# A change to a kernel

A Trainium2 kernel in raw Bass. Each change is traced through the code before it is run; then its result is given, and at the end why.

## The inputs

From the reference program:

~~~python
kernel_name = 'mk_macaron_d1_jaxref_r4_59a0f5'
~~~

The reference program's inputs, by name, type and shape:

~~~text
L0_attn_x: float32 [8, 1024, 256]
L0_attn_W: float32 [256, 256]
L0_attn_k_norm_w: float32 [16]
L0_attn_o_norm_w: float32 [256]
L0_attn_o_norm_b: float32 [256]
L0_attn_eta_raw: float32 [16]
L0_attn_lam_logit: float32 [16]
L0_ffn_wf: float32 [256, 256]
L0_ffn_uf: float32 [256, 256]
L0_ffn_bf: float32 [256]
L0_ffn_wi: float32 [256, 256]
L0_ffn_ui: float32 [256, 256]
L0_ffn_bi: float32 [256]
L0_ffn_wc: float32 [256, 256]
L0_ffn_uc: float32 [256, 256]
L0_ffn_bc: float32 [256]
L0_ffn_wo: float32 [256, 256]
L0_ffn_uo: float32 [256, 256]
L0_ffn_bo: float32 [256]
L0_ffn_in_c: float32 [256]
~~~

## The kernel

This version passes the check below. Parts that the changes do not touch are left out, as marked.

~~~python
from contextlib import ExitStack
import concourse.bass as bass
from concourse import mybir
F32 = mybir.dt.float32
I32 = mybir.dt.int32
ALU = mybir.AluOpType
ACT = mybir.ActivationFunctionType
AX = mybir.AxisListType
P = 128
B, L, D, H = 8, 1024, 256, 16
HD = D // H
KT = D // P
NB = L // P
C = 16
# ... lines 15 to 21 left out
WF, WI, WC, WO, WS, UF, UI, UC, UO = range(9)
class Link:
    def __init__(self, eng, sem, base):
        self.eng, self.sem, self.at = eng, sem, base
# ... lines 26 to 35 left out
def rsqrt(eng, link, y, x, a, src, eps, scale, ops):
    for k in ops:
        if k == 0:
            ins = eng.tensor_scalar(x, src, scale, eps, ALU.mult, ALU.add)
        elif k == 1:
            ins = eng.tensor_scalar(y.bitcast(I32), x.bitcast(I32), -0.5, MAGIC, ALU.mult, ALU.add)
        elif k % 3 == 2:
            ins = eng.tensor_tensor(a, y, y, ALU.mult)
        elif k % 3 == 0:
# ... lines 45 to 50 left out
class LayerNorm:
# ... lines 52 to 71 left out
    def apply(self, act, n, dst, src, tiles):
        act.wait_ge(self.found, (n + 1) * LN_OPS)
        for b in tiles:
            act.activation(dst[:, b, :], src[:, b, :], ACT.Identity, bias=self.nm[:, b:b + 1],
                           scale=self.rs[:, b:b + 1]).then_inc(self.applied, 1)
class Block:
    def __init__(self, n):
        self.n, self.p = n, n % 2
        self.real = 0 <= n < NB
        self.reuses = n >= 2
        self.landed = 16 * (n // 2 + 1)
        self.quarters_landed = 4 * self.landed
    def ahead(self, d):
        return Block(self.n + d)
def wait_pos(eng, sem, value):
    if value > 0:
        eng.wait_ge(sem, value)
# ... lines 89 to 103 stand in the diff
TILE = 8
SOLO = 6
JOIN = TILE * SOLO
FIRST_HOP = JOIN + 1
SECOND = TILE * NB
AT_POST = TILE
END = SECOND + TILE * NB + 3
# ... lines 111 to 116 stand in the diff
    table, counts, turn, behind_hop, ahead_of_hop = {}, [0] * 8, {}, {}, {}
    last_hop = None
    def put(bank, *key):
        table[key] = (bank, counts[bank])
        counts[bank] += 1
        if bank >= 4:
            behind_hop[key] = last_hop
    def singles(banks, *keys):
        for key in keys:
            k = turn.get(banks, 0)
            put(banks[k % len(banks)], *key)
            turn[banks] = k + 1
    def pairs(banks, *keys):
        for key in keys:
            for par in range(2):
                put(banks[par], *key, par)
# ... lines 133 to 139 stand in the diff
        elif name == "al":
            singles((4, 5), ("al", n))
        elif name in ("v01", "v23"):
            singles((4, 5), *four("v", n, (0, 1) if name == "v01" else (2, 3)))
        elif name in GRAMS:
            pairs((6, 7), ("g", n, int(name[1])))
        elif name in UNITS:
            m = int(name[2])
            put(6 + m % 2, "ta", n, m)
    singles((4, 5), *four("fr1", 0))
    for b in range(SOLO):
# ... lines 151 to 167 stand in the diff
        n = b - NB
        if t == 0 and n < NB:
            singles((4, 5) if i == JOIN else (2,), *four(*(("fr1", b) if n < 0 else ("fr2", n)), (2, 3)))
# ... lines 171 to 183 stand in the diff
def build(nc, x, weights, cols, rows, lanes, out):
    ctx = ExitStack()
    with ctx:
        def sb(name, shape):
# ... lines 188 to 190 left out
        x1_d = nc.dram_tensor("x1_scratch", (NB, P, B, D), F32).ap()
        xs_d = nc.dram_tensor("xs_scratch", (CHUNKS, P, LS * 32), F32).ap()
        kg_d = nc.dram_tensor("kg_scratch", (NB, P, 2 * P * HD), F32).ap()
        e_d = nc.dram_tensor("e_scratch", (2, P, P * HD), F32).ap()
        alpha_d = nc.dram_tensor("alpha_scratch", (NB, P, P), F32).ap()
# ... lines 196 to 218 left out
        rms = sb("rms", [P, P])
        BD = B * D
# ... lines 221 to 252 left out
        bank = [Bank(k, ps[k], sem) for k in range(8)]
        FILL, BEHIND_HOP, AHEAD_OF_HOP = fill_table()
        z_done = sem("p2_z_done")
        def refill(pe, *key):
            k, o = FILL[key]
            wait_pos(pe, bank[k].read, o)
            if BEHIND_HOP.get(key) is not None:
                pe.wait_ge(z_done, SETS * min(BEHIND_HOP[key] + 1, HOPS - 1))
            return bank[k]
        def filled(eng, *key):
            k, o = FILL[key]
            eng.wait_ge(bank[k].full, o + 1)
            return bank[k]
        def emptied(eng, *key):
            k, o = FILL[key]
            eng.wait_ge(bank[k].read, o + 1)
# ... lines 269 to 271 left out
        GATES = [(w, u, j * D + m * P, m) for w, u, j in ((WF, UF, 0), (WI, UI, 1)) for m in range(KT)]
        CAND = [(WC, UC, m * P, m) for m in range(KT)]
        XMM = [(0, w, col, m, k) for w, _, col, m in GATES for k in range(KT)] + \
# ... lines 275 to 277 left out
        NX, FI = len(XMM), len(GATES) * KT
        class Ffn:
            def __init__(self, tag, fr, ct, hs, solo, stats, xnT):
# ... lines 281 to 286 left out
                self.h_full = sem(f"{tag}_h_full")
# ... lines 288 to 290 left out
            def g_b(self, b):
                return [ps[2], ps[3]] if b.n < self.solo else [ps[1]]
            def h_b(self, b):
# ... lines 294 to 296 left out
            def pe_front(self, pe, b, fills):
                for j in fills:
                    r, k = j // 2, j % 2
                    pe.wait_ge(self.ln.applied, 8 * b.n + 4 * r + 4)
                    dst = refill(pe, self.fr, b.n, j)
                    for e in range(4):
                        mm = pe.transpose(dst.ps[:, e * P:(e + 1) * P], xn[:, 4 * r + e, k * P:(k + 1) * P], ident)
                    mm.then_inc(dst.full, 1)
            def act_front(self, act, b, fills):
                for j in fills:
                    r, k = j // 2, j % 2
                    if j in (0, 2):
                        wait_pos(act, self.h_full, 4 * (b.n - len(self.xnT)) + 2 + j)
# ... lines 310 to 312 left out
            def act_apply(self, act, b, tiles):
                if b.n > 0:
                    filled(act, self.fr, b.n - 1, 3)
                self.ln.apply(act, b.n, xn, xt[b.p], tiles)
            def pe_step(self, pe, b, t, lo=0, hi=2 * NX):
                fi_b, g_b = self.fi_b(b), self.g_b(b)
                turns = len(fi_b)
                banks = (fi_b[t % turns], g_b[t % turns])
                full = (self.fi_full, self.g_full)
                for x in range(lo, hi):
                    if t == 0 and x >= NX:
                        break
                    g, w, col, m, k = (XMM + CMM)[x]
                    if x == 0:
                        if t in (0, 4):
                            emptied(pe, self.fr, b.n, t // 2)
                            emptied(pe, self.fr, b.n, t // 2 + 1)
                        if t < turns:
                            wait_pos(pe, self.h_read, 5 * (b.n - 1) + self.freed(b, t))
                        else:
                            pe.wait_ge(self.fi_read, 8 * b.n + t - turns + 1)
                    if x == FI and t > 0:
                        wait_pos(pe, self.g_read, 8 * b.n + t - turns + 1)
                    if x == NX:
                        pe.wait_ge(self.c_done, 8 * b.n + t)
                    rhs = self.xnT[b.n % len(self.xnT)][:, k, t, :] if x < NX else cst[:, k * P:(k + 1) * P]
                    mm = pe.matmul(banks[g][:, col:col + P], wt[:, w, k, m * P:(m + 1) * P], rhs,
                                   start=(x in (0, FI)), stop=(k == KT - 1 and (t == 0 or x >= NX)),
                                   skip_group_check=True)
                    last = x + (NX if t == 0 else 0)
                    if last in (NX + FI - 1, 2 * NX - 1):
                        mm.then_inc(full[g], 1)
            def act_step(self, act, b, t, parts=(0, 1)):
                q = t % 2
                fi_b, g_b = self.fi_b(b), self.g_b(b)
                fi, gb = fi_b[t % len(fi_b)], g_b[t % len(g_b)]
                bias = bias0 if t == 0 else colv
                if 0 in parts:
# ... lines 351 to 358 left out
                if 1 in parts:
# ... lines 360 to 364 left out
            def dve_step(self, dve, b, t, parts=(0, 1)):
                q = t % 2
                if 0 in parts:
# ... lines 368 to 376 left out
                if 1 in parts:
# ... lines 378 to 381 left out
            def pe_cterm(self, pe, b):
                pe.wait_ge(self.c_done, 8 * b.n + 8)
                dst = refill(pe, self.ct, b.n)
                for k in range(KT):
# ... lines 386 to 404 stand in the diff
                dve.tensor_tensor(cterm, src.ps[:, 0:D], rowv[:, 0, :], ALU.add).then_inc(src.read, 1)
            def dve_h(self, dve, b, j):
                dve.wait_ge(self.h_full, 4 * b.n + j + 1)
                emptied(dve, self.ct, b.n)
                wait_pos(dve, self.x_done, 4 * b.n + j + 1 - len(self.hs))
                dve.tensor_tensor(self.hs[j % len(self.hs)], self.h_b(b)[j].rearrange("p (e d) -> p e d", e=2),
                                  cterm.unsqueeze(1).to_broadcast([P, 2, D]), ALU.add).then_inc(self.h_read, 2 if j == 0 else 1)
            def act_h(self, act, b, j):
                act.wait_ge(self.h_read, 5 * b.n + j + 2)
                h = self.hs[j % len(self.hs)]
                act.activation(h, h, ACT.Tanh).then_inc(self.h_act, 1)
            def dve_x(self, dve, b, j):
                dve.wait_ge(self.h_act, 4 * b.n + j + 1)
                v = xt[b.p][:, 2 * j:2 * j + 2, :]
                dve.scalar_tensor_tensor(out=v, in0=self.hs[j % len(self.hs)], scalar=0.5, in1=v,
                                         op0=ALU.mult, op1=ALU.add).then_inc(self.x_done, 1)
        ff = Ffn("f1", "fr1", "ct1", hs, SOLO, stats_buf[0], [cols_of(io[:, BD:2 * BD])])
        x_out = by_turns("p1_x_out")
        kg_out, xs_stored, alpha_out = sem("p1_kg_out"), sem("p1_xs_stored"), sem("p1_alpha_out")
        ln2 = LayerNorm(stats_buf[1], "p1_ln2", sem)
        sq_done, ms_done, key_done, kg_done, halves, g_half, solved = (
            sem(f"p1_{k}") for k in ("sq_done", "ms_done", "key_done", "kg_done", "halves", "g_half", "solved"))
        KEY_OPS, KG_OPS = 2, 4
        MS_OPS = 1 + RSQRT_OPS
        SOLVE = 2 + 2 * (C - 2)
# ... lines 430 to 441 left out
        def gram_of(f, par):
            gh, pp = f // 2, f % 2
            v = gram.rearrange("p (g r e) i -> p g r e i", r=4, e=2)
            return v[:, 8 * gh:8 * gh + 8, 2 * pp + par, :, :]
        def fills_of(name):
            return (0, 1) if name.endswith("01") else (2, 3)
# ... lines 448 to 456 stand in the diff
                ff.ln.stats_bn(dve, n, xt[b.p], bn_buf[3])
            elif name == "lc1":
                ff.ln.coefficients_bn(dve, n, bn_buf[3])
            elif name == "sums":
                dve.wait_ge(sq_done, n + 1)
                wait_pos(dve, key_done, KEY_OPS * n)
                link(dve.tensor_reduce(rms, by_head(key_half), AX.X, ALU.add))
            elif name == "rms":
# ... lines 465 to 467 left out
                rsqrt(dve, link, rms, rms_x, rms_a, rms, RMS_EPS, 1.0 / HD, range(RSQRT_OPS))
            elif name == "key":
# ... lines 470 to 472 left out
                dve.tensor_tensor(by_head(key_rows), by_head(key_rows), rms.unsqueeze(2).to_broadcast([P, P, HD]), ALU.mult).then_inc(key_done, 1)
            elif name == "keys":
                dve.wait_ge(key_done, KEY_OPS * n + 1)
                if n >= 2:
                    filled(dve, "ta", n - 2, 6)
                    filled(dve, "ta", n - 2, 7)
                dve.tensor_tensor(kv_of(n).rearrange("p (b h) w -> p b h w", h=H)[:, :, :, 0:HD], key_rows.rearrange("p (b h d) -> p b h d", h=H, d=HD),
# ... lines 480 to 487 stand in the diff
                    filled(dve, "g", n, 1, 0)
                    filled(dve, "g", n, 1, 1)
                for e in range(2):
                    dve.tensor_scalar(keyTm[:, e, :, :], keyT[:, 8 * gh:8 * gh + 8, :], w_mask[:, e:e + 1], None, ALU.mult).then_inc(halves, 1)
            elif name in GRAMS:
                f = int(name[1])
                for par in range(2):
                    dve.wait_ge(g_half, 8 * n + 2 * f + par + 1)
                    src = filled(dve, "g", n, f, par)
                    dve.scalar_tensor_tensor(out=gram_of(f, par),
                                             in0=src.ps.rearrange("p (g e i) -> p g e i", e=2, i=2 * C)[:, :, :, C:2 * C],
                                             scalar=mask[:, 1:2], in1=gram_of(f, par),
                                             op0=ALU.mult, op1=ALU.add).then_inc(src.read, 1)
        def prep_pool(pool, n, name):
            if name == "keys":
                wait_pos(pool, kg_out, 64 * n)
                pool.wait_ge(key_done, KEY_OPS * n + 1)
                for r in range(KG_OPS):
                    pool.tensor_tensor(kg_rows.rearrange("p (b h w) -> p b h w", h=H, w=2 * HD)[:, 2 * r:2 * r + 2, :, 0:HD],
# ... lines 507 to 512 stand in the diff
                else:
                    pe.wait_ge(ln2.applied, 8 * n + 8)
                for j in pair_of(name):
                    r, k = j // 2, j % 2
                    dst = refill(pe, "lt", n, j)
                    for e in range(4):
                        mm = pe.transpose(dst.ps[:, e * P:(e + 1) * P], xn2[:, 4 * r + e, k * P:(k + 1) * P], ident)
                    mm.then_inc(dst.full, 1)
            elif name in ("v01", "v23"):
                for j in fills_of(name):
                    if j == 0:
                        emptied(pe, "lt", n, 2)
                        emptied(pe, "lt", n, 3)
                    dst = refill(pe, "v", n, j)
                    for e in range(2):
                        for k in range(KT):
                            mm = pe.matmul(dst.ps[:, e * D:(e + 1) * D], xn2T[:, k, 2 * j + e, :], wt[:, WS, k, :],
                                           start=(e == 0 and k == 0), stop=(k == KT - 1), skip_group_check=True)
                    mm.then_inc(dst.full, 1)
            elif name in ("kt0", "kt1"):
                if name == "kt0":
                    pe.wait_ge(key_done, KEY_OPS * n + 1)
                for j in pair_of(name):
                    dst = refill(pe, "kt", n, j)
                    for e in range(4):
# ... lines 538 to 550 stand in the diff
                        tok = slice(32 * q, 32 * q + 32)
# ... lines 552 to 561 stand in the diff
                ln2.apply(act, n, xn2, xt[b.p], range(8))
            elif name in ("ap0", "ap1"):
                ff.act_apply(act, b, range(4 * int(name[2]), 4 * int(name[2]) + 4))
            elif name in ("lt0", "lt1"):
# ... lines 566 to 569 left out
            elif name == "square":
                act.activation(key_half, key_rows, ACT.Square).then_inc(sq_done, 1)
            elif name in ("v01", "v23"):
                for j in fills_of(name):
                    src = filled(act, "v", n, j)
                    if j == 0 and n >= 2:
                        filled(act, "ta", n - 2, 6)
                        filled(act, "ta", n - 2, 7)
                    act.copy(kv_of(n)[:, 32 * j:32 * j + 32, HD:2 * HD], by_head(src.ps)).then_inc(src.read, 1)
            elif name in ("kt0", "kt1"):
                for j in pair_of(name):
                    src = filled(act, "kt", n, j)
                    act.copy(keyT[:, 4 * j:4 * j + 4, :], src.ps.rearrange("p (g t) -> p g t", t=P)).then_inc(src.read, 1)
            elif name in GRAMS:
# ... lines 584 to 587 left out
                for par in range(2):
                    src = filled(act, "g", n, f, par)
                    act.activation(gram_of(f, par), src.ps.rearrange("p (g e i) -> p g e i", e=2, i=2 * C)[:, :, :, 0:C],
                                   ACT.Copy, scale=mask[:, 0:1]).then_inc(g_half, 1)
        INV = {"inv1": range(C - 2, 10, -1), "inv2": range(10, 4, -1), "inv3": range(4, 0, -1)}
# ... lines 593 to 596 left out
        def xs_of(m):
            kh, par = m // 2 % 2, m % 2
            return xs_rows[:, par, 16 * kh:16 * kh + 16, :]
        def solve_dve(dve, n, name):
            base = n * SOLVE
            if name in ("gt0", "gt1"):
# ... lines 603 to 608 left out
            if name == "gt1":
                link = Link(dve, solved, base)
                emptied(dve, "gt", n, 2)
                emptied(dve, "gt", n, 3)
# ... lines 613 to 615 left out
            for m in INV.get(name, ()):
                link = Link(dve, solved, base + 2 + 2 * (C - 2 - m))
# ... lines 618 to 624 left out
            if name in ("tt0", "tt1"):
                if n > 0:
                    filled(dve, "ta", n - 1, 6)
                    filled(dve, "ta", n - 1, 7)
                for j in pair_of(name)[1:]:
                    src = filled(dve, "tt", n, j)
# ... lines 631 to 637 stand in the diff
                dve.tensor_scalar(xs_of(m), src.ps.rearrange("p (k t) -> p k t", t=32), w_x, None, ALU.mult).then_inc(src.read, 1)
        def solve_act(act, n, name):
            if name == "al":
                src = filled(act, "al", n)
                wait_pos(act, alpha_out, 16 * n)
                act.copy(alpha[:, 2, :], src.ps[:, 0:P]).then_inc(src.read, 1)
            if name in ("tt0", "tt1"):
                if n > 0:
                    filled(act, "ta", n - 1, 6)
                    filled(act, "ta", n - 1, 7)
                for j in pair_of(name)[:1]:
                    src = filled(act, "tt", n, j)
# ... lines 650 to 656 stand in the diff
                act.activation(xs_of(m), src.ps.rearrange("p (k t) -> p k t", t=32), ACT.Copy, scale=w_x).then_inc(src.read, 1)
        def solve_pe(pe, n, name):
            if name in ("gt0", "gt1"):
                emptied(pe, "g", n, 3, 0)
                emptied(pe, "g", n, 3, 1)
                v = gram.rearrange("p l i -> p i l")
                for j in pair_of(name):
                    dst = refill(pe, "gt", n, j)
                    for e in range(4):
                        mm = pe.transpose(dst.ps[:, e * P:(e + 1) * P], v[:, 4 * j + e, :], ident)
                    mm.then_inc(dst.full, 1)
            if name == "al":
                pe.wait_ge(solved, n * SOLVE + 1)
                dst = refill(pe, "al", n)
                pe.transpose(dst.ps[:, 0:P], alpha_l, ident).then_inc(dst.full, 1)
            if name in ("tt0", "tt1"):
                pe.wait_ge(solved, (n + 1) * SOLVE)
                v = inv.rearrange("p (t i) -> p i t", i=C)
                for j in pair_of(name):
                    dst = refill(pe, "tt", n, j)
# ... lines 677 to 700 stand in the diff
            for behind, name in names:
                if 0 <= b.n - behind < NB:
                    prep(eng, b.n - behind, name)
                    solve(eng, b.n - behind, name)
        def nothing(eng, n, name):
# ... lines 706 to 710 left out
        def load_x(sp, b, quarters):
            for j in quarters:
                sp.wait_ge(ln2.applied, 8 * (b.n - 2) + 2 * j + 2)
                sp.wait_ge(x_out[b.p], b.ahead(-2).quarters_landed)
                sp.dma_start(xt[b.p][:, 2 * j:2 * j + 2, :], x_v[b.n][:, 2 * j:2 * j + 2, :]).then_inc(x_in[b.p], 16)
        def store_kg(sp, b, quarters):
            for j in quarters:
                part = slice(j * 2 * BD // 4, (j + 1) * 2 * BD // 4)
                sp.wait_ge(kg_done, KG_OPS * b.n + j + 1)
                sp.dma_start(kg_d[b.n][:, part], kg_rows[:, part]).then_inc(kg_out, 16)
        def store_alpha(sp, b):
            emptied(sp, "al", b.n)
            sp.dma_start(alpha_d[b.n], alpha[:, 2, :]).then_inc(alpha_out, 16)
        def store_xs(sp, b, qp):
            for m in range(4 * qp, 4 * qp + 4):
                emptied(sp, "ta", b.n, m)
            for r in range(2):
                sp.dma_start(xs_d[Q * b.n + 2 * qp + r], xs_out[:, r * C * LS * 2:(r + 1) * C * LS * 2]).then_inc(xs_stored, 16)
        def transfers(sp, b, t):
            prep, solve, stored = b.ahead(-1), b.ahead(-2), b.ahead(-3)
            if t in (0, 4) and stored.real:
                store_xs(sp, stored, t // 4)
            if t in (0, 1) and prep.real:
                store_x1(sp, prep, (2 * t, 2 * t + 1))
            if t in (2, 3) and prep.real and prep.ahead(2).real:
                load_x(sp, prep.ahead(2), (2 * t - 4, 2 * t - 3))
            if t == 3 and solve.real:
                store_alpha(sp, solve)
            if t in (6, 7) and prep.real:
                store_kg(sp, prep, (2 * t - 12, 2 * t - 11))
        def first_sp(sp):
            for b in blocks(SOLO):
                for t in range(TILE):
                    wait_pos(sp, ff.c_done, 8 * b.n + t)
                    transfers(sp, b, t)
# ... lines 746 to 760 stand in the diff
                ff.dve_x(dve, b, 0)
# ... lines 762 to 805 stand in the diff
                 0, stats_buf[2], [cols_of(io[:, BD:2 * BD]), cols_of(late[:, 0:BD])])
        ln3 = LayerNorm(stats_buf[3], "p2_ln", sem)
        E_BANK = ps[3]
        S_BANKS = psum[:, 4 * 512:8 * 512].rearrange("p (k w) -> p k w", w=SETS * HD)
# ... lines 810 to 831 left out
        def hop_states_pe(pe, s):
            j, a = divmod(s, 2)
            if s == 0:
                pe.wait_ge(ff.h_read, 5 * SOLO)
# ... lines 836 to 838 left out
            for kk in range(8):
                for g in range(Q):
                    k = 8 * g + kk
                    mm = pe.matmul(E_BANK[32 * g:32 * g + 32, 64 * kk:64 * kk + 64], xs_cols[:, k, C * a:C * a + 2 * C], zbd[:, k, :],
                                   start=True, stop=True, skip_group_check=True)
            mm.then_inc(ks_full, 1)
        def hop_update_pe(pe, s):
# ... lines 846 to 848 left out
            for k in range(4, 8):
                wait_pos(pe, bank[k].read, AHEAD_OF_HOP[s][k])
            pe.wait_ge(e_done, s + 1)
            pe.wait_ge(kg_in[a], 64 * (j + 1))
            for kk in range(8):
                for g in range(Q):
                    k = 8 * g + kk
                    mm = pe.matmul(S_BANKS[:, k, :], kgb[32 * g:32 * g + 32, a, P * kk:P * kk + P], es[a][32 * g:32 * g + 32, 64 * kk:64 * kk + 64],
                                   start=True, stop=True, skip_group_check=True)
            mm.then_inc(kte_full, 1)
# ... lines 859 to 893 left out
        def post_dve(dve, i):
            b, u = post_of(i)
            if b is None:
# ... lines 897 to 907 left out
            elif u == 2:
                ln3.coefficients_bn(dve, n, bn_buf[1])
            elif u == 5:
# ... lines 911 to 913 left out
        def post_act(act, i, half):
            b, u = post_of(i)
            if b is None:
                return
            tiles = range(4 * half, 4 * half + 4)
            if u == 3:
                ln3.apply(act, b.n, xn, xn, tiles)
            elif u == 6:
                fg.ln.apply(act, b.n, xn, xt[b.p], tiles)
        def post_pool(pool, i):
            b, u = post_of(i)
            if b is None:
# ... lines 926 to 937 left out
        def step_of(i):
            b, t = divmod(i, TILE)
            if b < NB:
                return ff, Block(b), t
            return (fg, Block(b - NB), t) if b < 2 * NB else (None, None, t)
        def ending(i):
            b, t = divmod(i, TILE)
            if t != 0 or i == JOIN or b > 2 * NB:
                return None, None
            return (ff, Block(b - 1)) if b <= NB else (fg, Block(b - 1 - NB))
        def starting(i):
            f, b, t = step_of(i + 1)
            return (f, b) if f is not None and t == 0 else (None, None)
        def period_of(i, part):
            b, t = divmod(i, TILE)
            return Block(b), PERIOD[t][part]
        def second_pe(pe):
            for i in range(JOIN, END):
# ... lines 956 to 958 left out
                new, nxt = starting(i)
                if s is not None:
                    hop_states_pe(pe, s)
                for r in range(2):
                    if done is not None:
                        old.pe_h(pe, done, 2 + r)
                    if t == 0 and f is not None and r == 0:
                        f.pe_front(pe, b, (2,))
                if i == SECOND:
                    pe.wait_ge(ff.h_read, 5 * NB)
                if f is not None:
                    f.pe_step(pe, b, t, *((0, NX) if t == 0 else (NX, NX + FI)))
                if t == 0 and f is not None:
                    f.pe_front(pe, b, (3,))
                if s is not None:
# ... lines 974 to 993 stand in the diff
                f, b, t = step_of(i)
                s = hop_at(i)
                old, done = ending(i)
                new, nxt = starting(i)
                if s is not None:
                    hop_act(act, s)
                post_act(act, i, 0)
                if t == 0 and f is not None:
                    if i == SECOND:
                        act.wait_ge(ff.h_full, 4 * NB)
                    f.act_front(act, b, (2,))
                if f is not None:
                    f.act_step(act, b, t, (0,))
                    if t == 0:
                        f.act_front(act, b, (3,))
                if s is not None:
# ... lines 1010 to 1034 stand in the diff
        def second_dve(dve):
            for i in range(JOIN, END):
                f, b, t = step_of(i)
                s = hop_at(i)
                old, done = ending(i)
                if i == SECOND + TILE:
                    dve.wait_ge(kg_out, 64 * NB)
                if done is not None:
                    for j in (2, 3):
                        if old is ff:
                            ff.dve_x(dve, done, j - 2)
                        old.dve_h(dve, done, j)
                if f is not None:
                    f.dve_step(dve, b, t, (0,))
                if s is not None:
# ... lines 1050 to 1073 stand in the diff
                load_kg(sp, s)
            for i in range(JOIN, END):
                b, t = divmod(i, TILE)
                s = hop_at(i)
                cur, u = post_of(i)
                if u == 0:
# ... lines 1080 to 1082 left out
                    if n == 0:
                        filled(sp, "fr1", NB - 1, 3)
                    else:
                        filled(sp, "fr2", n - 1, 3)
# ... lines 1087 to 1090 left out
                if s is not None:
# ... lines 1092 to 1095 left out
                prep = Block(b - 1)
                transfers(sp, Block(b), t)
                if t == 1 and prep.real and not prep.ahead(2).real:
                    sp.wait_ge(ln2.applied, 8 * (prep.n + 1))
                    sp.wait_ge(x_out[prep.p], prep.quarters_landed)
                    sp.dma_start(xt[prep.p], x1_d[prep.n + 2 - NB]).then_inc(x1_in[prep.p], 16)
                n = b - 1 - NB
# ... lines 1103 to 1105 left out
                if t == 2 and n >= 0 and n + 2 < NB:
                    sp.wait_ge(o_out[n % 2], Block(n).landed)
                    sp.dma_start(xt[n % 2], x1_d[n + 2]).then_inc(x1_in[n % 2], 16)
            for p in range(2):
                sp.wait_ge(o_out[p], 16 * (NB // 2))
# ... lines 1111 to 1113 left out
        def tables_dve(dve, t):
# ... lines 1115 to 1132 left out
            elif t == 1:
# ... lines 1134 to 1185 left out
        def tables_pe(pe):
            dst = refill(pe, "tab", 0)
            pe.wait_ge(cs, TAB_OPS)
            for k in range(3):
                mm = pe.transpose(dst.ps[:, k * P:(k + 1) * P], spread3[k], ident)
            mm.then_inc(dst.full, 1)
        with nc.Block() as block:
# ... lines 1193 to 1216 left out
            def _(pe):
                pe.wait_ge(w_in, 16 * 9)
                pe.wait_ge(v_in, 48)
                for g, u in enumerate((UF, UI, UC)):
                    for m in range(KT):
                        for k in range(KT):
                            mm = pe.matmul(ps[0][:, g * KT + m:g * KT + m + 1], wt[:, u, k, m * P:(m + 1) * P],
                                           colv[:, 3, k:k + 1], start=(k == 0), stop=(k == KT - 1))
                mm.then_inc(cu, 1)
# ... lines 1226 to 1280 left out
~~~

## The check

Each version is built for the chip and then run in the instruction-level simulator with its race detector on. The run must end, and the outputs must be finite and agree with the reference within bounds. A version can fail by a data race, a semaphore race, a deadlock, NaN or inf, wrong values, a read of memory that it has not written, or a refusal by the build. The simulator fills memory that was never written with NaN and refuses most reads of bytes that still belong to an earlier tile.

## Change 1, to the kernel above

~~~diff
--- before.py
+++ after.py
@@ -89,15 +89,15 @@
 class Bank:
     def __init__(self, k, ps, sem):
         self.ps, self.full, self.read = ps, sem(f"bank{k}_full"), sem(f"bank{k}_read")
-PERIOD = {0: ([(2, "g3")], [(1, "ln2")]),
-          1: ([(3, "ta4"), (2, "gt0")], [(2, "gt1"), (3, "ta5"), (2, "inv1"), (1, "apply")]),
-          2: ([(1, "lt0"), (3, "ta6")], [(1, "lt1"), (2, "al"), (1, "square"), (2, "inv2")]),
-          3: ([(3, "ta7"), (1, "v01")], [(1, "v23"), (2, "inv3"), (1, "sums")]),
-          4: ([(2, "tt0")], [(2, "tt1"), (1, "rms"), (1, "key")]),
-          5: ([(2, "ta0")], [(1, "keys"), (2, "ta1"), (-1, "ln1")]),
-          6: ([(1, "kt0"), (2, "ta2")], [(1, "kt1"), (1, "km0"), (-1, "lc1")]),
-          7: ([(1, "g0"), (-1, "ap0")], [(1, "g1"), (1, "km1"), (-1, "ap1")])}
-LAST_GRAM, LAST_UNIT = [(1, "g2")], [(2, "ta3")]
+PERIOD = {0: ([(2, "g3ab")], [(2, "g3cd")], [], [(1, "ln2_joined")]),
+          1: ([(2, "gt0")], [(3, "ta4ab"), (1, "lc2")], [(3, "ta4cd")], [(2, "gt1"), (2, "inv1"), (1, "apply")]),
+          2: ([(3, "ta5ab")], [(3, "ta5cd")], [(1, "lt0")], [(2, "al"), (2, "inv2")]),
+          3: ([(1, "lt1"), (1, "square")], [(3, "ta6ab")], [(1, "v01")], [(3, "ta6cd"), (1, "v23"), (2, "inv3")]),
+          4: ([(3, "ta7ab"), (1, "sums")], [(3, "ta7cd"), (1, "rms")], [(2, "tt0")], [(2, "tt1"), (1, "key")]),
+          5: ([(1, "keys"), (2, "ta0ab")], [(2, "ta0cd")], [(2, "ta1ab")], [(2, "ta1cd"), (-1, "ln1")]),
+          6: ([(1, "kt0"), (-1, "lc1")], [(2, "ta2ab")], [(2, "ta2cd"), (1, "km0")], [(1, "kt1"), (-1, "ap0")]),
+          7: ([(1, "g0ab")], [(1, "g0cd"), (-1, "ap1")], [(1, "g1ab")], [(1, "g1cd"), (1, "km1")])}
+CLOSE = ([(1, "g2ab")], [(1, "g2cd")], [(2, "ta3ab")], [(2, "ta3cd")])
 GRAMS = ("g0", "g1", "g2", "g3")
 UNITS = tuple(f"ta{m}" for m in range(8))
 HOPS = 2 * CHUNKS
@@ -111,6 +111,9 @@
 def hop_at(i):
     s = i - FIRST_HOP
     return s if 0 <= s < HOPS else None
+def unit_of(name):
+    base = name.rstrip("abcd")
+    return base, name[len(base):]
 def pair_of(name):
     return (0, 1) if name.endswith("0") else (2, 3)
 def fill_table():
@@ -133,7 +136,8 @@
     def four(name, n, js=range(4)):
         return [(name, n, j) for j in js]
     def piece(name, n):
-        if not 0 <= n < NB:
+        name, parts = unit_of(name)
+        if not 0 <= n < NB or (parts and "a" not in parts):
             return
         if name[:2] in ("gt", "tt", "lt", "kt"):
             singles((4, 5), *four(name[:2], n, pair_of(name)))
@@ -151,17 +155,16 @@
         for t in range(TILE):
             if t == 0 and b > 0:
                 singles((4, 5), *four("fr1", b, (2, 3)))
-            for behind, name in PERIOD[t][0]:
+            for part in range(4):
+                if (b, t, part) == (0, 4, 3):
+                    singles((4, 5), ("tab", 0))
+                for behind, name in PERIOD[t][part]:
+                    piece(name, b - behind)
+        for part in range(4):
+            if part == 2:
+                singles((4, 5), *four("fr1", b + 1, (0, 1)))
+            for behind, name in CLOSE[part]:
                 piece(name, b - behind)
-            if (b, t) == (0, 4):
-                singles((4, 5), ("tab", 0))
-            for behind, name in PERIOD[t][1]:
-                piece(name, b - behind)
-        for behind, name in LAST_GRAM:
-            piece(name, b - behind)
-        singles((4, 5), *four("fr1", b + 1, (0, 1)))
-        for behind, name in LAST_UNIT:
-            piece(name, b - behind)
         singles((4, 5), ("ct1", b))
     for i in range(JOIN, END):
         b, t = divmod(i, TILE)
@@ -171,13 +174,15 @@
         if hop_at(i) is not None:
             last_hop = hop_at(i)
             ahead_of_hop[last_hop] = list(counts)
-        for behind, name in PERIOD[t][0] + PERIOD[t][1] + (LAST_GRAM if t == TILE - 1 else []):
-            piece(name, b - behind)
+        for part in range(4):
+            for behind, name in PERIOD[t][part]:
+                piece(name, b - behind)
         if t == TILE - 1:
-            if n + 1 < NB:
-                singles((4, 5), *four(*(("fr1", b + 1) if n + 1 < 0 else ("fr2", n + 1)), (0, 1)))
-            for behind, name in LAST_UNIT:
-                piece(name, b - behind)
+            for part in range(4):
+                if part == 2 and n + 1 < NB:
+                    singles((4, 5), *four(*(("fr1", b + 1) if n + 1 < 0 else ("fr2", n + 1)), (0, 1)))
+                for behind, name in CLOSE[part]:
+                    piece(name, b - behind)
             if n < NB:
                 singles((2,), ("ct1", b) if n < 0 else ("ct2", n))
     return table, behind_hop, ahead_of_hop
@@ -386,19 +391,20 @@
                     mm = pe.matmul(dst.ps[:, 0:D], cst[:, k * P:(k + 1) * P], wt[:, UO, k, :],
                                    start=(k == 0), stop=(k == KT - 1))
                 mm.then_inc(dst.full, 1)
-            def pe_h(self, pe, b, j):
-                if j == 0:
+            def pe_h(self, pe, b, j, halves=(0, 1)):
+                if j == 0 and 0 in halves:
                     pe.wait_ge(self.fi_read, 8 * b.n + 8)
                 h_b = self.h_b(b)
-                if h_b[j] is self.g_b(b)[-1]:
+                if 0 in halves and h_b[j] is self.g_b(b)[-1]:
                     pe.wait_ge(self.g_read, 8 * b.n + 8)
-                if j >= 2 and h_b[j] is h_b[j - 2]:
+                if 0 in halves and j >= 2 and h_b[j] is h_b[j - 2]:
                     pe.wait_ge(self.h_read, 5 * b.n + j)
-                for e in range(2):
+                for e in halves:
                     for k in range(KT):
                         mm = pe.matmul(h_b[j][:, e * D:(e + 1) * D], self.xnT[b.n % len(self.xnT)][:, k, 2 * j + e, :], wt[:, WO, k, :],
                                        start=(e == 0 and k == 0), stop=(k == KT - 1), skip_group_check=True)
-                mm.then_inc(self.h_full, 1)
+                if 1 in halves:
+                    mm.then_inc(self.h_full, 1)
             def dve_cterm(self, dve, b):
                 src = filled(dve, self.ct, b.n)
                 wait_pos(dve, self.h_read, 5 * b.n)
@@ -448,9 +454,13 @@
         def prep_dve(dve, n, name):
             b = Block(n)
             link = Link(dve, ms_done, n * MS_OPS)
-            if name == "ln2":
+            name, parts = unit_of(name)
+            if name in GRAMS and "d" not in parts:
+                return
+            if name == "ln2" or (name == "ln2_joined" and n >= SOLO):
                 dve.wait_ge(ff.x_done, 4 * (n + 1))
                 ln2.stats_bn(dve, n, xt[b.p], bn_buf[0])
+            elif name == "lc2":
                 ln2.coefficients_bn(dve, n, bn_buf[0])
             elif name == "ln1":
                 dve.wait_ge(x_in[b.p], b.quarters_landed)
@@ -480,8 +490,8 @@
                                   lam_tok.unsqueeze(1).unsqueeze(3).to_broadcast([P, B, H, HD]), ALU.mult).then_inc(key_done, 1)
             elif name in ("km0", "km1"):
                 gh = int(name[2])
-                emptied(dve, "kt", n, 2)
-                emptied(dve, "kt", n, 3)
+                emptied(dve, "kt", n, 2 * gh)
+                emptied(dve, "kt", n, 2 * gh + 1)
                 if gh == 0:
                     dve.wait_ge(ms_done, n * MS_OPS + 1)
                 else:
@@ -507,6 +517,7 @@
                                        key_rows.rearrange("p (b h d) -> p b h d", h=H, d=HD)[:, 2 * r:2 * r + 2, :, :],
                                        g_tok.unsqueeze(1).unsqueeze(3).to_broadcast([P, 2, H, HD]), ALU.mult).then_inc(kg_done, 1)
         def prep_pe(pe, n, name):
+            name, parts = unit_of(name)
             if name in ("lt0", "lt1"):
                 if name == "lt0":
                     pe.wait_ge(ln2.applied, 8 * n + 4)
@@ -538,13 +549,16 @@
                         mm = pe.transpose(dst.ps[:, e * P:(e + 1) * P], key_rows[:, (4 * j + e) * P:(4 * j + e + 1) * P], ident)
                     mm.then_inc(dst.full, 1)
             elif name in GRAMS:
-                gram_pe(pe, n, int(name[1]))
-        def gram_pe(pe, n, f):
+                gram_pe(pe, n, int(name[1]), parts)
+        def gram_pe(pe, n, f, parts):
             gh, pp = f // 2, f % 2
-            pe.wait_ge(halves, 4 * n + 2 * gh + 2)
-            dst = [refill(pe, "g", n, f, par) for par in range(2)]
+            if "a" in parts:
+                pe.wait_ge(halves, 4 * n + 2 * gh + 2)
+                dst = [refill(pe, "g", n, f, par) for par in range(2)]
+            else:
+                dst = [bank[FILL["g", n, f, par][0]] for par in range(2)]
             mm = [None, None]
-            for g in range(8):
+            for g in [2 * "abcd".index(part) + e for part in parts for e in range(2)]:
                 for q in range(Q):
                     for par in range(2):
                         row = slice(32 * (2 * pp + par), 32 * (2 * pp + par) + 32)
@@ -552,10 +566,14 @@
                         mm[par] = pe.matmul(dst[par].ps[tok, 64 * g:64 * g + 64].rearrange("p (e i) -> p e i", e=2),
                                             keyT[row, 8 * gh + g, tok], keyTm[row, :, g, tok],
                                             start=True, stop=True, skip_group_check=True)
-            for par in range(2):
-                mm[par].then_inc(dst[par].full, 1)
+            if "d" in parts:
+                for par in range(2):
+                    mm[par].then_inc(dst[par].full, 1)
         def prep_act(act, n, name):
             b = Block(n)
+            name, parts = unit_of(name)
+            if name in GRAMS and "d" not in parts:
+                return
             if name == "apply":
                 if n > 0:
                     filled(act, "gt", n - 1, 3)
@@ -631,7 +649,8 @@
                     for a in range(2):
                         ins = dve.tensor_scalar(invT_of(a, j), src.ps.rearrange("p (i l) -> p i l", i=4), mask[:, a:a + 1], None, ALU.mult)
                     ins.then_inc(src.read, 1)
-            if name in UNITS and int(name[2]) % 2 == 1:
+            name, parts = unit_of(name)
+            if name in UNITS and "d" in parts and int(name[2]) % 2 == 1:
                 m = int(name[2])
                 src = filled(dve, "ta", n, m)
                 wait_pos(dve, xs_stored, 32 * (2 * n + m // 4))
@@ -650,7 +669,8 @@
                     for a in range(2):
                         ins = act.activation(invT_of(a, j), src.ps.rearrange("p (i l) -> p i l", i=4), ACT.Copy, scale=mask[:, a:a + 1])
                     ins.then_inc(src.read, 1)
-            if name in UNITS and int(name[2]) % 2 == 0:
+            name, parts = unit_of(name)
+            if name in UNITS and "d" in parts and int(name[2]) % 2 == 0:
                 m = int(name[2])
                 src = filled(act, "ta", n, m)
                 wait_pos(act, xs_stored, 32 * (2 * n + m // 4))
@@ -677,24 +697,26 @@
                     for e in range(4):
                         mm = pe.transpose(dst.ps[:, e * P:(e + 1) * P], v[:, 4 * j + e, :], ident)
                     mm.then_inc(dst.full, 1)
+            name, parts = unit_of(name)
             if name in UNITS:
                 m = int(name[2])
-                if m == 0:
+                if m == 0 and "a" in parts:
                     emptied(pe, "tt", n, 2)
                     emptied(pe, "tt", n, 3)
                     pe.wait_ge(key_done, KEY_OPS * (n + 1))
                     emptied(pe, "v", n, 2)
                     emptied(pe, "v", n, 3)
                 qp, kh, par = m // 4, m // 2 % 2, m % 2
-                dst = refill(pe, "ta", n, m)
+                dst = refill(pe, "ta", n, m) if "a" in parts else bank[FILL["ta", n, m][0]]
                 tok = slice(32 * (2 * qp + par), 32 * (2 * qp + par) + 32)
-                for k in range(16):
+                for k in [4 * "abcd".index(part) + r for part in parts for r in range(4)]:
                     for c in range(SETS):
                         lane = SETS * (16 * kh + k) + c
                         mm = pe.matmul(dst.ps[32 * c:32 * c + 32, 32 * k:32 * k + 32],
                                        kv_of(n)[tok, lane, :], invT[tok, lane, :],
                                        start=True, stop=True, skip_group_check=True)
-                mm.then_inc(dst.full, 1)
+                if "d" in parts:
+                    mm.then_inc(dst.full, 1)
         def blocks(count):
             return [Block(i) for i in range(count)]
         def pieces(eng, b, names, prep, solve):
@@ -746,15 +768,14 @@
         def first_dve(dve):
             for b in blocks(SOLO):
                 for t in range(8):
-                    pieces(dve, b, PERIOD[t][0], prep_dve, solve_dve)
+                    for part in (0, 1):
+                        pieces(dve, b, PERIOD[t][part], prep_dve, solve_dve)
                     ff.dve_step(dve, b, t)
                     if b.n == 0:
                         tables_dve(dve, t)
-                    if t == 0 and b.ahead(-1).real:
-                        for j in (2, 3):
-                            ff.dve_x(dve, b.ahead(-1), j)
-                    pieces(dve, b, PERIOD[t][1], prep_dve, solve_dve)
-                pieces(dve, b, LAST_GRAM + LAST_UNIT, prep_dve, solve_dve)
+                    for part in (2, 3):
+                        pieces(dve, b, PERIOD[t][part], prep_dve, solve_dve)
+                pieces(dve, b, CLOSE[1], prep_dve, solve_dve)
                 ff.dve_cterm(dve, b)
                 ff.dve_h(dve, b, 0)
                 ff.dve_h(dve, b, 1)
@@ -762,44 +783,52 @@
                 ff.dve_h(dve, b, 2)
                 ff.dve_x(dve, b, 1)
                 ff.dve_h(dve, b, 3)
+                ff.dve_x(dve, b, 2)
+                pieces(dve, b, CLOSE[3], prep_dve, solve_dve)
+                ff.dve_x(dve, b, 3)
+                prep_dve(dve, b.n, "ln2")
         def first_pool(pool):
             for b in blocks(SOLO):
                 for t in range(8):
-                    pieces(pool, b, PERIOD[t][1], prep_pool, nothing)
+                    pieces(pool, b, PERIOD[t][0], prep_pool, nothing)
         def first_pe(pe):
             for b in blocks(SOLO):
                 for t in range(8):
-                    ff.pe_step(pe, b, t, 0, NX)
+                    ff.pe_step(pe, b, t, 0, 6)
+                    pieces(pe, b, PERIOD[t][0], prep_pe, solve_pe)
+                    ff.pe_step(pe, b, t, 6, NX)
                     if t == 0 and b.n > 0:
                         ff.pe_front(pe, b, (2, 3))
-                    pieces(pe, b, PERIOD[t][0], prep_pe, solve_pe)
-                    ff.pe_step(pe, b, t, NX, 2 * NX)
+                    pieces(pe, b, PERIOD[t][1], prep_pe, solve_pe)
+                    ff.pe_step(pe, b, t, NX, NX + 6)
+                    pieces(pe, b, PERIOD[t][2], prep_pe, solve_pe)
+                    ff.pe_step(pe, b, t, NX + 6, 2 * NX)
                     if (b.n, t) == (0, 4):
                         tables_pe(pe)
-                    pieces(pe, b, PERIOD[t][1], prep_pe, solve_pe)
+                    pieces(pe, b, PERIOD[t][3], prep_pe, solve_pe)
                 ff.pe_h(pe, b, 0)
-                pieces(pe, b, LAST_GRAM, prep_pe, solve_pe)
+                pieces(pe, b, CLOSE[0], prep_pe, solve_pe)
                 ff.pe_h(pe, b, 1)
+                pieces(pe, b, CLOSE[1], prep_pe, solve_pe)
                 ff.pe_front(pe, b.ahead(1), (0, 1))
-                pieces(pe, b, LAST_UNIT, prep_pe, solve_pe)
                 ff.pe_h(pe, b, 2)
+                pieces(pe, b, CLOSE[2], prep_pe, solve_pe)
                 ff.pe_cterm(pe, b)
                 ff.pe_h(pe, b, 3)
+                pieces(pe, b, CLOSE[3], prep_pe, solve_pe)
         def first_act(act):
             for b in blocks(SOLO):
                 for t in range(8):
+                    pieces(act, b, PERIOD[t][0], prep_act, solve_act)
                     if t == 0 and b.n > 0:
                         ff.act_front(act, b, (2, 3))
-                    pieces(act, b, PERIOD[t][0], prep_act, solve_act)
+                    pieces(act, b, PERIOD[t][1], prep_act, solve_act)
                     ff.act_step(act, b, t)
-                    if t == 0 and b.n > 0:
-                        for j in (2, 3):
-                            ff.act_h(act, b.ahead(-1), j)
-                    pieces(act, b, PERIOD[t][1], prep_act, solve_act)
-                pieces(act, b, LAST_GRAM, prep_act, solve_act)
+                    for part in (2, 3):
+                        pieces(act, b, PERIOD[t][part], prep_act, solve_act)
+                pieces(act, b, CLOSE[1], prep_act, solve_act)
                 ff.act_front(act, b.ahead(1), (0, 1))
-                pieces(act, b, LAST_UNIT, prep_act, solve_act)
-                for j in (0, 1):
+                for j in range(4):
                     ff.act_h(act, b, j)
         late = kg_rows
         fg = Ffn("f2", "fr2", "ct2", hs + [late[:, BD + k * 512:BD + (k + 1) * 512].rearrange("p (e d) -> p e d", e=2) for k in range(2)],
@@ -974,20 +1003,17 @@
                     hop_update_pe(pe, s)
                 if f is not None and t > 0:
                     f.pe_step(pe, b, t, NX + FI, 2 * NX)
-                if f is not None and t < 7:
-                    f.pe_step(pe, b, t + 1, 0, FI)
-                pieces(pe, *period_of(i, 0), prep_pe, solve_pe)
-                if f is not None and t < 7:
-                    f.pe_step(pe, b, t + 1, FI, NX)
+                for part in range(4):
+                    if f is not None and t < 7:
+                        f.pe_step(pe, b, t + 1, 3 * part, 3 * part + 3)
+                    elif f is not None:
+                        f.pe_h(pe, b, part // 2, (part % 2,))
+                    pieces(pe, *period_of(i, part), prep_pe, solve_pe)
                 if f is not None and t == 7:
-                    f.pe_h(pe, b, 0)
-                pieces(pe, *period_of(i, 1), prep_pe, solve_pe)
-                if f is not None and t == 7:
-                    f.pe_h(pe, b, 1)
-                    pieces(pe, Block(i // TILE), LAST_GRAM, prep_pe, solve_pe)
-                    if nxt is not None:
-                        new.pe_front(pe, nxt, (0, 1))
-                    pieces(pe, Block(i // TILE), LAST_UNIT, prep_pe, solve_pe)
+                    for part in range(4):
+                        if part == 2 and nxt is not None:
+                            new.pe_front(pe, nxt, (0, 1))
+                        pieces(pe, Block(i // TILE), CLOSE[part], prep_pe, solve_pe)
                     f.pe_cterm(pe, b)
         def second_act(act):
             for i in range(JOIN, END):
@@ -1010,25 +1036,20 @@
                     state_act(act, s)
                 if f is not None:
                     f.act_step(act, b, t, (1,))
-                if i == JOIN:
-                    for j in (2, 3):
-                        ff.act_h(act, Block(SOLO - 1), j)
                 if done is not None:
                     for j in (2, 3) if old is ff else range(4):
                         old.act_h(act, done, j)
-                for part in range(2):
+                for part in range(4):
                     pieces(act, *period_of(i, part), prep_act, solve_act)
                 post_act(act, i, 1)
                 if t == 7:
-                    pieces(act, Block(i // TILE), LAST_GRAM, prep_act, solve_act)
+                    pieces(act, Block(i // TILE), CLOSE[1], prep_act, solve_act)
                 if nxt is not None:
                     if i == SECOND - 1:
                         act.wait_ge(ff.h_full, 4 * (NB - 1) + 2)
                     if new is fg and nxt.n == 1:
                         act.wait_ge(kg_out, 64 * NB)
                     new.act_front(act, nxt, (0, 1))
-                if t == 7:
-                    pieces(act, Block(i // TILE), LAST_UNIT, prep_act, solve_act)
                 if t == 7 and f is ff:
                     for j in (0, 1):
                         ff.act_h(act, b, j)
@@ -1050,24 +1071,22 @@
                     state_dve(dve, s)
                 if f is not None:
                     f.dve_step(dve, b, t, (1,))
-                if i == JOIN:
-                    for j in (2, 3):
-                        ff.dve_x(dve, Block(SOLO - 1), j)
                 if done is not None:
                     for j in (2, 3) if old is ff else range(4):
                         old.dve_x(dve, done, j)
                 post_dve(dve, i)
-                for part in range(2):
+                for part in range(4):
                     pieces(dve, *period_of(i, part), prep_dve, solve_dve)
                 if t == 7 and f is not None:
-                    pieces(dve, Block(i // TILE), LAST_GRAM + LAST_UNIT, prep_dve, solve_dve)
+                    for part in (1, 3):
+                        pieces(dve, Block(i // TILE), CLOSE[part], prep_dve, solve_dve)
                     f.dve_cterm(dve, b)
                     for j in (0, 1):
                         f.dve_h(dve, b, j)
         def second_pool(pool):
             for i in range(JOIN, END):
                 post_pool(pool, i)
-                pieces(pool, *period_of(i, 1), prep_pool, nothing)
+                pieces(pool, *period_of(i, 0), prep_pool, nothing)
         def second_sp(sp):
             for s in range(2):
                 load_xs(sp, s)
~~~

### Trace

1. Inventory, hunk by hunk.
 - `PERIOD` goes from two lists per step to four parts. Grams and units split into `ab`/`cd`, `ln2` becomes `ln2_joined` plus `lc2`, and `CLOSE` replaces `LAST_GRAM`/`LAST_UNIT`.
 - `unit_of` is new: it strips a suffix.
 - `fill_table`/`piece`: fill order of banks 2, 4 to 7.
 - `pe_h` gains `halves` (h banks, `h_full`).
 - `prep_dve`: suffix parsing, the `ln2`/`lc2` split (`bn_buf[0]`, `ln2.found`), and `km` waits on `kt`.
 - `prep_pe`, `gram_pe`, `prep_act`, `solve_*`: partial fills of banks 6 and 7.
 - `first_dve/pool/pe/act`: new order; `dve_x` and `act_h` of halves 2 and 3 move to the end of the block.
 - `second_*`: four parts; the `i == JOIN` blocks go; pool takes part 0.

2. Do fill order and PE issue order agree? In the solo phase at t=0, the table puts `fr1` 2,3 (banks 4/5), then `g3` (6/7). PE issues `g3ab`, `fr1`, `g3cd`; the bank groups are disjoint, so each bank's order agrees. At (0,4), `tab` is placed before part 3, and `tables_pe` runs just before part 3. At the close, `fr1` 0,1 precede `ct1` on both sides, and the CLOSE items use 6/7 only. Between any `ab` and its `cd`, no other fill of 6 or 7 appears: `g2ab,g2cd,ta3ab,ta3cd,g3ab,g3cd,ta4ab,ta4cd`. These counts agree.

3. Do the split loops cover every index once? For a gram, `2 * "abcd".index(part) + e` gives g=0..3 for `ab` and 4..7 for `cd`. For a unit, `4 * index + r` gives k=0..7, then 8..15. Increments of `full` are under `"d" in parts`, on the last matmul, and the Trainium skill's TensorE page says matmuls complete in program order, so one increment covers both halves. The `cd` half skips `refill`, but its `ab` half already waited on the same queue. Covered.

4. Is the weaker `km` wait enough? `km0` reads `keyT[:, 0:8]`, written by `act.copy(keyT[:, 4 * j:4 * j + 4, :]` for j=0,1, and it waits on `kt` 2*0 and 2*0+1. `km1` reads groups 8..15, j=2,3, and waits on those. The old `keyTm` was read by `g2`,`g3` of n-1; `kt` of n is transposed later on PE, so its `full`, and then its `read`, follow those matmuls. `km1` additionally has `filled(dve, "g", n, 1, 0)` and `1, 1`. Closed by those waits.

5. Does the solo tail deadlock? DVE runs h0, h1, x0, h2, x1, h3, x2, `ta3cd`, x3, `ln2`. Act runs `g2cd`, front(0,1), then `act_h` 0..3. `act_h` j=3 waits `h_read >= 5n+5`: h0 adds 2, h1 to h3 add 1 each, total 5. `dve_h` 2 waits `x_done >= 4n+3-len(hs)`, which with two buffers is 4n+1, met by x0. PE reaches `ta3cd` after `pe_h` 3, which awaits nothing later on DVE. `prep_dve(dve, b.n, "ln2")` then waits `x_done >= 4(n+1)`, and x3 has just been issued. No cycle for n=0..5.

6. Do halved `pe_h` calls keep their waits? At t=7, part//2 and part%2 give (0,0),(0,1),(1,0),(1,1). Waits are under `0 in halves`, the increment under `1 in halves`, so `h_full` gains 2 there and 2 at the next step's j=2,3. The total of 4 per block stands. The removed JOIN work (block 5, j=2,3) is now in the solo tail, so nothing is dropped.

7. Does every renamed piece survive `unit_of`? `name.rstrip("abcd")` removes any trailing run of those letters, not only a known suffix. Trying each:
 - "g3ab" → "g3"; "ta4cd" → "ta4".
 - "al", "apply", "square", "sums", "rms", "key", "keys", "lc1", "lc2", "ap0", "km0", "v23" all end in other characters and are unchanged.
 - "ln2" is unchanged.
 - "ln2_joined" ends in "d", which is stripped; the next letter "e" stops it. The result is ("ln2_joine", "d").

8. Follow that. In `prep_dve`, `name, parts = unit_of(name)` comes before `if name == "ln2" or (name == "ln2_joined" and n >= SOLO):`. The local `name` is "ln2_joine", so the second clause is false for every n. The gram early return does not apply, and no other branch matches. Blocks n=0..5 get statistics from the direct call with "ln2" at the end of `first_dve`. Blocks n=6 and 7 have only `ln2_joined`: at i=56 and i=64, t=0, part 3, with b-1=6 and 7. No other printed line calls `ln2.stats_bn`. Statistics for n=6 and 7 are therefore never issued.

9. What happens at `lc2` for n=6, at i=57, part 1? DVE runs `ln2.coefficients_bn(dve, 6, bn_buf[0])` with no `stats_bn` of block 6 before it. The body of `LayerNorm` is left out. What shows is that `apply` waits `self.found >= (n + 1) * LN_OPS`, a per-block absolute count. Coefficients read what statistics wrote on the same engine, and the Trainium skill's VectorE page says the per-op DRAIN does not make such a read safe, so a wait or an explicit drain between them is needed in a kernel passing a race detector. If `found` carries that link, after block 5 it stands at 6*LN_OPS and the statistics' increments for block 6 never come. Either coefficients wait for ever or Act's `apply` waits `found >= 7*LN_OPS` for ever. If no increment belonged to `stats_bn`, the coefficients would instead come from block 5's stale `bn_buf[0]`, giving wrong values.

10. Consequence of the hang: without `ln2.applied` reaching 8*6+4, PE stops at `lt0` of n=6 (`pe.wait_ge(ln2.applied, 8 * n + 4)`), and SP stops at its `ln2.applied` wait of 56. Nothing else increments these.

11. Remaining places: pool's `keys` is in `PERIOD[5][0]` and pool uses part 0 in both phases. `key` at part 3 of t=4 precedes it. No earlier failure appears.

12. Weighing: the lost statistics for blocks 6 and 7 are certain on every schedule. The expected first symptom is a deadlock on the `ln2` count; stale coefficients giving wrong values is the lesser alternative, dependent on unprinted lines.

Verdict before the run: it deadlocks (chance of passing: 3 in 100).

### Result

The version deadlocked.

~~~text
DeadlockException: Deadlock detected!
simulate(): machine quiescent with 43 timeline(s) still parked — deadlock:
  core 0 I-10936: parked on SemWait { wait: SyncWait { sync_type: semaphore, id: 109, ant_name: Some("bank4_read"), wait_mode: sem_ge_imm, wait_value: Some(32), wait_reg: None }, receive_overhead_ns: 29 }
  core 0 I-2486: parked on SemWait { wait: SyncWait { sync_type: semaphore, id: 114, ant_name: Some("bank7_full"), wait_mode: sem_ge_imm, wait_value: Some(12), wait_reg: None }, receive_overhead_ns: 11 }
  core 0 I-323: parked on SemWait { wait: SyncWait { sync_type: semaphore, id: 113, ant_name: Some("bank6_read"), wait_mode: sem_ge_imm, wait_value: Some(12), wait_reg: None }, receive_overhead_ns: 0 }
  core 0 I-5805: parked on SemWait { wait: SyncWait { sync_type: semaphore, id: 142, ant_name: Some("p1_key_done"), wait_mode: sem_ge_imm, wait_value: Some(5), wait_reg: None }, receive_overhead_ns: 35 }
[cut]
~~~

## Trying a fix

The cut message shows a cycle in solo period b=3, before blocks 6 and 7. Recounting `fill_table`, `bank4_read` 32 is PE's refill for `("v", 2, 2)`, and `bank7_full` 12 is fill 11 of bank 7, `("ta", 0, 7)`. Act's `v01` branch awaits that fill before reading v 0, so as not to overwrite `kv_of`, but change 1 moved `ta7` to t=4, behind `v23`. PE needs Act's read to get past `v23`. `bank6_read` 12 (`ta6`) and `p1_key_done` 5 follow from it. With that wait kept, PE must issue `ta7` before `v23`. Moving both v pieces behind `ta7cd` in part 1 keeps the bank 4/5 order, with Act's reads before `act_step`; `v23` beside `tt0` in part 2 would deadlock. Steps 7 and 8's suffix slip needs its own cure: a name `rstrip` leaves whole.

~~~diff
--- before.py
+++ after.py
@@ -90,9 +90,9 @@
     def __init__(self, k, ps, sem):
         self.ps, self.full, self.read = ps, sem(f"bank{k}_full"), sem(f"bank{k}_read")
-PERIOD = {0: ([(2, "g3ab")], [(2, "g3cd")], [], [(1, "ln2_joined")]),
+PERIOD = {0: ([(2, "g3ab")], [(2, "g3cd")], [], [(1, "ln2_late")]),
           1: ([(2, "gt0")], [(3, "ta4ab"), (1, "lc2")], [(3, "ta4cd")], [(2, "gt1"), (2, "inv1"), (1, "apply")]),
           2: ([(3, "ta5ab")], [(3, "ta5cd")], [(1, "lt0")], [(2, "al"), (2, "inv2")]),
-          3: ([(1, "lt1"), (1, "square")], [(3, "ta6ab")], [(1, "v01")], [(3, "ta6cd"), (1, "v23"), (2, "inv3")]),
-          4: ([(3, "ta7ab"), (1, "sums")], [(3, "ta7cd"), (1, "rms")], [(2, "tt0")], [(2, "tt1"), (1, "key")]),
+          3: ([(1, "lt1"), (1, "square")], [(3, "ta6ab")], [], [(3, "ta6cd"), (2, "inv3")]),
+          4: ([(3, "ta7ab"), (1, "sums")], [(3, "ta7cd"), (1, "v01"), (1, "v23"), (1, "rms")], [(2, "tt0")], [(2, "tt1"), (1, "key")]),
           5: ([(1, "keys"), (2, "ta0ab")], [(2, "ta0cd")], [(2, "ta1ab")], [(2, "ta1cd"), (-1, "ln1")]),
           6: ([(1, "kt0"), (-1, "lc1")], [(2, "ta2ab")], [(2, "ta2cd"), (1, "km0")], [(1, "kt1"), (-1, "ap0")]),
@@ -458,5 +458,5 @@
             if name in GRAMS and "d" not in parts:
                 return
-            if name == "ln2" or (name == "ln2_joined" and n >= SOLO):
+            if name == "ln2" or (name == "ln2_late" and n >= SOLO):
                 dve.wait_ge(ff.x_done, 4 * (n + 1))
                 ln2.stats_bn(dve, n, xt[b.p], bn_buf[0])
~~~

PE now issues all of `ta7` before either v piece, so Act's wait can be met. The v fills stay between `lt1` and `tt0`, which leaves their bank 4/5 ordinals unchanged, and Act empties them before `act_step`. Blocks 6 and 7 regain their statistics. The remaining risk is a left-out wait or a shared buffer that relied on the earlier v copy, or another fault of the four-part order that this early deadlock hid; the printed waits show none. Chance of passing: 77 in 100.

The patched version passed the check.

The run confirms that both mends together pass; neither was run alone, and nothing was run on a chip. The patch cures both faults and keeps the wait. It gives up the spread of `v01` and `v23` over two parts; moving `ta7` ahead of `v01` would also meet that wait. "Act's reads before `act_step`" holds only in `first_act`: `second_act` runs `act_step` first. The `tt0` warning guesses at left-out lines of `act_step`.

## Why change 1 failed

The rule comes from the code: a wait needs its increment issued without passing through that wait. The old `PERIOD[3]` kept it by listing `(3, "ta7")` ahead of `(1, "v01")`. In-order PE matmuls and Act's strict FIFO, per the Trainium skill, would hang a chip as well (not run). The second fault's rule: a piece's name must come out of `unit_of` as its branch spells it.

The trace in hindsight. The outcome was reached by a wrong cause: the stop is at n=2 in the solo phase. Step 11, "No earlier failure appears", is false. Step 10, "PE stops at `lt0` of n=6", is false for this run: PE stops at `v23` of n=2. Step 12's "expected first symptom is a deadlock on the `ln2` count" is false: the waits printed are on banks 4, 6, 7 and `key_done`.

Steps 7 and 8 are true of the code, but the failing run stopped before blocks 6 and 7, so that second fault did not show. The patched version lacks it, since "ln2_late" keeps its "e". Step 9 rested on the left-out `LayerNorm` body; step 5 on the unprinted `len(hs)`.

To carry over. When a static schedule shared by several engines is reordered, list each piece's cross-block waits, such as `v01` on `ta7` of block n-2, and check on the first block where they apply that nothing the producer's engine must pass before it issues the producer depends, directly or through another engine, on that piece's reads.
